# A change to a kernel

A Trainium2 kernel in raw Bass. Each change is traced through the code before it is run; then its result is given, and at the end why.

## The inputs

From the reference program:

~~~python
kernel_name = 'mk_sandwich_d1_jaxref_r8_8b87e7'
~~~

The reference program's inputs, by name, type and shape:

~~~text
L0_attn_hidden_states: float32 [2, 512, 512]
L0_attn_Wq_a: float32 [512, 192]
L0_attn_q_a_ln_w: float32 [192]
L0_attn_Wq_b: float32 [192, 6144]
L0_attn_Wkv_a: float32 [512, 128]
L0_attn_kv_a_ln_w: float32 [64]
L0_attn_Wkv_b: float32 [64, 8192]
L0_attn_Wo: float32 [4096, 512]
L0_ffn_w1q: float32 [1376, 128]
L0_ffn_a1: float32 [2, 512]
L0_ffn_b1: float32 [1376, 2]
L0_ffn_w3q: float32 [1376, 128]
L0_ffn_a3: float32 [2, 512]
L0_ffn_b3: float32 [1376, 2]
L0_ffn_w2q: float32 [512, 344]
L0_ffn_a2: float32 [2, 1376]
L0_ffn_b2: float32 [512, 2]
~~~

## The kernel

This version passes the check below. Parts that the changes do not touch are left out, as marked.

~~~python
import concourse.bass as bass
from concourse import mybir
import numpy as np
F32 = mybir.dt.float32
F32R = mybir.dt.float32r
ALU = mybir.AluOpType
ACT = mybir.ActivationFunctionType
AX = mybir.AxisListType
P = 128
BATCH, SEQ, D = 2, 512, 512
TOK = BATCH * SEQ
TB = TOK // P
QB = SEQ // P
DC = D // P
H, PAIRS = 32, 16
RQ, RKV = 192, 64
NOPE, ROPE, VD = 128, 64, 128
HR = ROPE // 2
LAT = RQ + RKV + ROPE
SCALE = float(NOPE + ROPE) ** -0.5
LN_EPS, RMS_EPS = 1e-5, 1e-6
# ... lines 22 to 35 stand in the diff
FOLD = 4
W2C = HID // FOLD
RT = (W2C + P - 1) // P
RROWS = [min(P, W2C - P * r) for r in range(RT)]
SQA_COLS = 2 * 2 * P + 2 * RKV
SQ_COLS = SQA_COLS + 2 * 2 * ROPE
WT0 = 3
SV_COLS = 2 * RKV + 2 * D
# ... lines 44 to 56 left out
def build(nc, x_d, wa_d, lnw_d, cst_d, kcs_d, sq_d, sv_d, w13_d, bs_d, a13_d, a2_d, w2_d, b2_d, out_d):
# ... lines 58 to 62 left out
    ident = keep.take("ident", [P, P])
    keep_eps = keep.take("eps", [P, 8])
    cst = keep.take("cst", [P, 3 * SEQ + 8])
    ot = keep.take("ot", [P, TB, PAIRS, P])
# ... lines 67 to 69 left out
    sin1 = cst[:, 2 * SEQ:3 * SEQ]
    eps = keep_eps
    eps_ln, eps_rms = eps[:, 0:1], eps[:, 1:2]
# ... lines 73 to 75 left out
    sqa0 = att.take("sqa0", [P, SQA_COLS])
# ... lines 77 to 89 left out
    qswp = att.take("qswp", [P, 2, SEQ])
# ... lines 91 to 96 left out
    sve = Map(nc, att.at - 4 * 4 * QB * SEQ, att.at).take("sve", [P, NE, SV_COLS])
# ... lines 98 to 104 left out
    xa = fir.take("xa", [P, TB, D])
# ... lines 106 to 120 left out
    wt = fi2.take("wt", [P, 2 * P])
# ... lines 122 to 125 left out
    o_s = pro.take("o_s", [P, 2, 2, PAIRS // 2, P], F32R)
# ... lines 127 to 165 left out
    z2 = ff3.take("z2", [P, 2, D])
    yo = ff3.take("yo", [P, 2, D])
    st3 = ff3.take("st3", [P, 2, 16])
    st4 = ff3.take("st4", [P, 2, 6])
    bank = [nc.alloc_psum_tensor(f"bank{i}", [P, 512], F32) for i in range(8)]
# ... lines 171 to 177 left out
        return rsum[:, 4 * QB * (p % 2):4 * QB * (p % 2 + 1)]
    def sum_of(p, k):
        return sums(p)[:, UNITS + k:UNITS + k + 1] if k < UNITS else sums(p + 1)[:, k - UNITS:k - UNITS + 1]
# ... lines 181 to 187 stand in the diff
        return Semaphores((n, nc.alloc_semaphore(f"{phase}_{n}")) for n in words.split())
    f = sems("first", """eps_set table_set stats_made_raw ident_zero ident_made wa_in lnw_in cst_in kcs_in stats_made std_made rstd_made xn_made
# ... lines 190 to 192 left out
    sve_in = [nc.alloc_semaphore(f"sve_in{j}") for j in range(NE)]
    early_out = [nc.alloc_semaphore(f"early_out{j}") for j in range(NE)]
    x_in = [nc.alloc_semaphore(f"x_in{t}") for t in range(TB)]
    a = sems("attention", """sqa_in0 sqa_in1 sqr_in sv_in wt_made wt_moved wq_made wq_hi_made wq_split rope_hi_made rope_lo_made rope_split q_made q_rotated pe_added qt_hi_made qt_split
        s_made s_masked exp_made p_turned p_moved o_made rinv_made r_made r_moved r_out r_in o_scaled
        wvo_made wvo_moved wvo_out""")
    c = sems("projection", """xn2_made wv_in0 wv_in1 wv_in2 wv_copied wv_hi_made wv_split o_hi_made o_split o_used x1_first x1_in w13_in bs_in a13_in
# ... lines 200 to 204 left out
    xb = x_d.rearrange("b (t p) d -> (b t) p d", p=P)
    ob = out_d.rearrange("b (t p) d -> (b t) p d", p=P)
    block = nc.Block()
    with block:
        @block.sync
# ... lines 210 to 226 stand in the diff
                n = 1 if p == PAIRS else 2
                sp.wait_ge(a.r_moved, p + 1)
                sp.dma_start(rinv_d[0:n].rearrange("s h i q -> (s h i) q"), r16[0:n * UNITS]).then_inc(a.r_out, 16)
                sp.wait_ge(a.r_out, 16 * (p + 1))
                for h in range(2):
                    sp.dma_start(rsb[RKV * h:RKV * (h + 1), 0:n, :],
                                 rinv_d[0:n, h].rearrange("s i q -> s (i q)").unsqueeze(0).to_broadcast([RKV, n, SEQ]))\
                      .then_inc(a.r_in, 16)
            def load_rope(w):
                sp.wait_ge(a.rope_split, w)
                sp.dma_start(sqr[:, :], sq_d[w][:, SQA_COLS:]).then_inc(a.sqr_in, 16)
            def load_factors(w):
# ... lines 239 to 242 left out
                sp.dma_start(sqa[w % 2][:, :], sq_d[w][:, 0:SQA_COLS]).then_inc((a.sqa_in0, a.sqa_in1)[w % 2], 16)
            def load_sv(p):
                sp.wait_ge(a.wvo_made, p)
                sp.dma_start(sv[:, :], sv_d[p]).then_inc(a.sv_in, 16)
# ... lines 247 to 266 left out
            for k in range(PAIRS // 2):
# ... lines 268 to 271 left out
                if k == PAIRS // 2 - 1:
                    sp.wait_ge(a.wvo_out, 16 * (PAIRS - NE))
# ... lines 274 to 279 left out
            sp.dma_start(x1[:, 0:2, :], xb[0:2].rearrange("t p d -> p t d")).then_inc(c.x1_first, 16)
            sp.wait_ge(c.wv_split, PAIRS)
            sp.dma_start(a13[:, :, :], a13_d).then_inc(c.a13_in, 16)
            sp.dma_start(x1[:, 2:TB, :], xb[2:TB].rearrange("t p d -> p t d")).then_inc(c.x1_in, 16)
# ... lines 284 to 291 left out
            for t in range(TB):
                for j, cols in enumerate(HALVES[::-1] if t == TB - 1 else (slice(0, D),)):
                    sp.wait_ge(g.out_made, t + 1 + j)
                    sp.dma_start(ob[t][:, cols], yo[:, t % 2, cols]).then_inc(
# ... lines 296 to 300 left out
        def _(pool):
# ... lines 302 to 326 left out
            def body(p, last=False):
                for b in (1,) if last else (1, 0):
                    for h in range(2):
                        gi = 4 * p + (2 if b else 4) + h
                        pool.wait_ge(a.qt_split, gi)
                        add_rotated(gi, h)
                        if b and h == 0 and not last:
                            pool.wait_ge(a.pe_added, gi + 1)
                            rope_lo(p + 1)
                        query_lo(gi, b, h, gi + 1)
            for t in range(3, TB + 3):
                if 0 <= t - 3 < TB:
                    u = t - 3
                    pool.wait_ge(f.krot_parts, 3 * (u + 1))
                    nc.gpsimd.tensor_tensor(kvn[:, u, RKV:P], kra[:, u, :], krb[:, u, :], ALU.add).then_inc(f.kvn_made, 1)
                    pool.wait_ge(f.q_scaled, u + 1)
                    nc.gpsimd.tensor_copy(qn[:, u, RQ:2 * P], qn[:, u, P:RQ]).then_inc(f.q_doubled, 1)
# ... lines 344 to 365 left out
            for hf in range(2):
                for r in range(RT):
                    n = RROWS[r]
                    for k in range(1, FOLD):
                        pool.wait_ge(g.gu_made, 12 * hf + 4 * r + k + 1)
# ... lines 371 to 381 left out
        def _(act):
            def lat_view(t):
                return bank[2 + t % 2]
            def weights_hi(w, first=False):
# ... lines 386 to 389 left out
                pv = absorbed(w)[:, 0:4 * RKV].rearrange("p (k h n) -> p k h n", k=2, h=2)
                nc.scalar.activation(w1_hi[:, :, RKV:P], rope(0), ACT.Copy)
                nc.scalar.activation(w2[:, :, RKV:P], rope(1), ACT.Copy).then_inc(a.rope_hi_made, 1)
                nc.scalar.activation(w1_hi[:, :, 0:RKV], pv[:, 0], ACT.Copy)
# ... lines 394 to 400 stand in the diff
                    act.wait_ge(a.s_made, s_done)
                nc.scalar.activation(qt_hi[:, b, h, P:SEQ], qrot[:, h, P:SEQ], ACT.Copy).then_inc(a.qt_hi_made, 1)
            def exponent(U, k, s_first=False, old=None):
                n = P * (k % QB + 1)
                act.wait_ge(a.s_masked, U + 1)
                if not s_first:
                    act.wait_ge(a.p_turned, U - 3)
                if old is not None:
                    act.wait_ge(a.rinv_made, old)
                nc.scalar.activation(pr[:, k % 4, 0:n], ss[:, RING[k], 0:n], ACT.Exp, bias=negmax[:, k % 8:k % 8 + 1],
                                     scale=-1.0, accum_out=sum_of(U // PU, k)).then_inc(a.exp_made, 1)
            def move_p(U, k, old=None):
                i, h, b = k % QB, k // QB % 2, k // UNITS
                act.wait_ge(a.p_turned, U + 1)
                if old is not None:
                    act.wait_ge(a.o_made, old)
                nc.scalar.activation(pt[:, b, h, 0:i + 1, i * P:(i + 1) * P],
                                     bank[2 + k % 2][:, 0:(i + 1) * P].rearrange("p (j q) -> p j q", q=P),
                                     ACT.Copy).then_inc(a.p_moved, 1)
            def move_r(p):
                n = UNITS if p == PAIRS else 2 * UNITS
                act.wait_ge(a.r_made, p + 1)
                if p < PAIRS:
                    act.wait_ge(a.p_turned, PU * p + UNITS + 1)
                if p:
                    act.wait_ge(a.o_scaled, 2 * p - 1)
                nc.scalar.activation(r16[0:n], bank[2][0:n, 3 * P:], ACT.Copy).then_inc(a.r_moved, 1)
            def split_weights(q):
# ... lines 429 to 441 stand in the diff
                                     scale=cst[:, 3 * SEQ:3 * SEQ + 1]).then_inc(c.lp_hi_made, 1)
            def second_deviation(u):
                act.wait_ge(c.dve_step, 9 * u + 7)
                nc.scalar.activation(st2[:, 8:9], st2[:, 7:8], ACT.Sqrt, bias=eps_ln).then_inc(c.std2_made, 1)
            def normalise_sum(u):
# ... lines 447 to 450 left out
                nc.scalar.activation(xn2[:, :], x1[:, u, :], ACT.Identity, scale=st2[:, 11:12],
                                     bias=st2[:, 12:13]).then_inc(c.xn2_made, 1)
            def move_turned(u):
                act.wait_ge(c.y_turned, u + 1)
# ... lines 455 to 469 stand in the diff
                    if k == (2 if first else 1) and not last:
                        weights_hi(p + 1)
# ... lines 472 to 479 left out
                    if k == 10 and p + NE < PAIRS:
                        act.wait_ge(a.wvo_made, p + NE + 1)
                        if first:
                            act.wait_ge(early_out[NE - 1], 16)
                        else:
                            act.wait_ge(a.wvo_out, 16 * p)
                        nc.scalar.activation(vs[:, :], bank[6][:, :], ACT.Copy).then_inc(a.wvo_moved, 1)
            act.wait_ge(f.eps_set, 1)
            nc.scalar.activation(eps[:, 2:3], eps_ln, ACT.Sqrt).then_inc(f.table_set, 1)
            def deviation(t):
                act.wait_ge(f.stats_made, t + 1)
                nc.scalar.activation(st1[:, t, 8:9], st1[:, t, 7:8], ACT.Sqrt, bias=eps_ln).then_inc(f.std_made, 1)
            def move_early(t):
                for j, b, _ in EARLY[t]:
                    act.wait_ge(a.wvo_made, j + 1)
                    nc.scalar.activation(early[j], bank[b][:, :], ACT.Copy).then_inc(a.wvo_moved, 1)
            def turned_hi(u):
# ... lines 497 to 499 left out
                nc.scalar.activation(xt_hi[:, u % 4, :, :], bank[u % 2][:, :].rearrange("p (c n) -> p c n", c=DC),
                                     ACT.Copy).then_inc(f.xt_hi_made, 1)
            deviation(0)
            for t in range(TB + 4):
                if 0 <= t - 3 < TB:
                    u = t - 3
                    act.wait_ge(f.lat_made, u + 1)
                    nc.scalar.activation(sqj[:, 0, :], lat_view(u)[:, 0:RQ], ACT.Square, scale=RQ ** -0.5,
                                         accum_out=st1[:, u, 10:11]).then_inc(f.squares_summed, 1)
                    nc.scalar.activation(sqj[:, 1, 0:RKV], lat_view(u)[:, RQ:RQ + RKV], ACT.Square, scale=RKV ** -0.5,
                                         accum_out=st1[:, u, 11:12]).then_inc(f.squares_summed, 1)
# ... lines 511 to 517 stand in the diff
                if 0 <= t - 4 < TB:
                    u = t - 4
                    tq = bank[TQ[u % 2]]
                    act.wait_ge(f.qk_turned, u + 1)
                    if u % QB == 0:
                        nc.scalar.activation(kt1[:, u // QB, :], tq[:, 2 * P:3 * P], ACT.Copy).then_inc(f.kt1_made, 1)
                    nc.scalar.activation(ql_hi[:, :, u * P:(u + 1) * P],
                                         tq[:, 0:2 * P].rearrange("p (c n) -> p c n", c=2), ACT.Copy)
                    nc.scalar.activation(kt_hi[:, u * P:(u + 1) * P], tq[:, 2 * P:3 * P], ACT.Copy)\
                      .then_inc(f.qk_hi_made, 1)
                if t == 0:
                    act.wait_ge(f.wa_in, 16)
                    for k in range(DC):
# ... lines 531 to 539 stand in the diff
                if t == TB + 2:
                    nc.scalar.activation(eps[:, 3:4], eps_ln, ACT.Exp)
                    act.wait_ge(early_out[0], 16)
                    exponent(0, 0, True)
            move_early(TB + 2)
            for j in range(1, 4):
# ... lines 546 to 551 stand in the diff
            body(PAIRS - 1, last=True)
            act.wait_ge(a.o_made, 2 * PAIRS - 1)
            split_weights(8)
            split_weights(9)
            split_output(0, 1)
# ... lines 557 to 561 left out
            for t in range(TB + 1):
                if 0 < t < TB:
                    split_output(t, 1)
                if 0 <= t - 1 < TB:
                    u = t - 1
                    act.wait_ge(c.dve_step, 9 * u + 2)
                    nc.scalar.activation(st2[:, 8:9], st2[:, 7:8], ACT.Sqrt, bias=eps_ln).then_inc(c.std1_made, 1)
                    act.wait_ge(c.dve_step, 9 * u + 4)
                    nc.scalar.activation(zb[:, :], bank[product(u)][:, :], ACT.Identity, scale=st2[:, 9:10],
                                         bias=st2[:, 10:11]).then_inc(c.z_made, 1)
# ... lines 572 to 583 left out
                if t in (3, 4):
                    nc.scalar.activation(w13_hi[:, t - 3, :], w13[:, t - 3, :], ACT.Copy).then_inc(g.w_hi_made, 1)
                if t == 2:
                    act.wait_ge(c.o_split, 2)
                    act.wait_ge(c.bs_in, 16)
                    nc.scalar.activation(bs_s[:, :], bs[:, :], ACT.Copy, scale=cst[:, 3 * SEQ + 5:3 * SEQ + 6]).then_inc(g.bs_hi_made, 1)
                if t == 3:
                    act.wait_ge(g.b2_in, 16)
                    nc.scalar.activation(b2_s[:, :], b2[:, :], ACT.Copy).then_inc(g.b2_hi_made, 1)
                if t == 5:
                    act.wait_ge(c.o_split, 10)
                    act.wait_ge(c.xt2_moved, QB)
                    nc.scalar.activation(xf_hi[:, 0:SEQ], xft[:, 0:SEQ], ACT.Copy).then_inc(g.xf_hi_made, 1)
            def down_hi(hf, r):
                n = RROWS[r]
                act.wait_ge(g.fold_added, 3 * (3 * hf + r + 1))
                nc.scalar.activation(fs_hi[0:n, hf, r, :], fs[0:n, hf, r, :], ACT.Copy).then_inc(g.fs_hi_made, 1)
            def lora_down_hi(hf):
                act.wait_ge(g.la_made, RT * (hf + 1))
                nc.scalar.activation(l2[:, hf, :], bank[3][:, :], ACT.Copy, scale=LORA_SCALE).then_inc(g.l2_hi_made, 1)
            for hf in range(2):
                for n in range(12):
                    G, rows = 12 * hf + n, RROWS[n // FOLD]
                    act.wait_ge(g.gate_made, G + 1)
                    if G >= 2:
                        act.wait_ge(g.gu_made, G - 1)
# ... lines 610 to 618 left out
                    if G == 9:
# ... lines 620 to 622 left out
                        nc.scalar.activation(xf_hi[:, SEQ:TOK], xft[:, SEQ:TOK], ACT.Copy).then_inc(g.xf_hi_made, 1)
                    if G == 12:
                        act.wait_ge(g.wd_in, 16)
                        nc.scalar.activation(wd_hi[:, :, :], wd[:, :, :], ACT.Copy).then_inc(g.wd_hi_made, 1)
                    if n in (7, 11):
                        down_hi(hf, n // FOLD - 1)
                    if G == 13:
# ... lines 630 to 644 stand in the diff
            def weights_lo(w):
                dve.wait_ge(a.wq_hi_made, w + 1)
                pv = absorbed(w)[:, 0:4 * RKV].rearrange("p (k h n) -> p k h n", k=2, h=2)
# ... lines 648 to 660 stand in the diff
                    dve.wait_ge(a.s_made, QB * (gi - 2) + 1)
                nc.vector.tensor_tensor(qrot[:, h, :], bank[6 + h][:, :], cos1, ALU.mult).then_inc(a.q_rotated, 1)
            def mask_and_max(U, k, first=False):
# ... lines 664 to 667 left out
                nc.vector.tensor_tensor_reduce(out=ss[:, RING[k], 0:n], in0=bank[k % 2][:, 0:n], in1=mask[:, SEQ - n:SEQ],
                                               scale=-SCALE, scalar=3.4e38, op0=ALU.add, op1=ALU.min,
                                               accum_out=negmax[:, k % 8:k % 8 + 1]).then_inc(a.s_masked, 1)
            def invert(p):
                n = UNITS if p == PAIRS else 2 * UNITS
                dve.wait_ge(a.exp_made, PU * p + n - UNITS if p < PAIRS else PU * PAIRS)
# ... lines 674 to 676 left out
            def scale_o(p, b):
                dve.wait_ge(a.r_in, 32 * (p + b + 1))
                dve.wait_ge(a.o_made, 2 * p + b + 1)
                nc.vector.tensor_tensor(ot[:, b * QB:(b + 1) * QB, p, :],
                                        o_bank(b)[:, :].rearrange("p (t n) -> p t n", t=QB),
                                        rsb[:, 1 - b, :].rearrange("p (t n) -> p t n", t=QB), ALU.mult).then_inc(a.o_scaled, 1)
# ... lines 683 to 692 left out
            def split_output(t, hh):
                dve.wait_ge(c.o_hi_made, 2 * t + hh + 1)
                nc.vector.tensor_tensor(o_s[:, hh, 1, :, :], ot[:, t, 8 * hh:8 * hh + 8, :],
                                        o_s[:, hh, 0, :, :].bitcast(F32), ALU.subtract).then_inc(c.o_split, 1)
# ... lines 697 to 701 left out
            def body(p, first=False, last=False):
                for k in range(PU):
                    n = k + 2
                    if n < PU or not last:
                        mask_and_max(PU * p + n, n % PU)
                    if k == 7:
# ... lines 708 to 714 stand in the diff
                    b, r, gi = (1, k, 4 * p + 2) if k < UNITS else (0, k - UNITS, 4 * p + 4)
                    if k < UNITS or not last:
                        if first and k in (1, 2):
                            rotate_swapped(gi + k - 1, k - 1)
                            if k == 1:
                                rotate_own(gi, 0)
# ... lines 721 to 723 left out
                        elif r == 1:
                            rotate_swapped(gi + 1, 1)
                        elif r in (0, 2) and not (first and k == 0):
                            rotate_own(gi + r // 2, r // 2)
                        if k == 2 and not first and not last:
# ... lines 729 to 738 stand in the diff
            def moments(t):
                dve.wait_ge(x_in[t], 16)
                nc.vector.bn_stats(st1[:, t, 0:6], xa[:, t, :]).then_inc(f.stats_made_raw, 1)
                dve.wait_ge(f.stats_made_raw, t + 1)
                nc.vector.bn_aggr(st1[:, t, 6:8], st1[:, t, 0:6]).then_inc(f.stats_made, 1)
            def normalise(t):
                dve.wait_ge(f.std_made, t + 1)
                nc.vector.reciprocal(st1[:, t, 9:10], st1[:, t, 8:9]).then_inc(f.rstd_made, 1)
                dve.wait_ge(f.rstd_made, t + 1)
                nc.vector.tensor_scalar(xn[:, t, :], xa[:, t, :], st1[:, t, 6:7], st1[:, t, 9:10],
                                        ALU.subtract, ALU.mult).then_inc(f.xn_made, 1)
            def turned_lo(u):
                dve.wait_ge(f.xt_hi_made, u + 1)
                nc.vector.tensor_tensor(xt_lo[:, u % 4, :, :], bank[u % 2][:, :].rearrange("p (c n) -> p c n", c=DC),
# ... lines 753 to 760 stand in the diff
                    if u == 0:
                        dve.wait_ge(f.lnw_in, 16)
# ... lines 763 to 769 left out
                    nc.vector.tensor_tensor(krb[:, u, HR:ROPE], lat[:, RQ + RKV:LAT - HR], kcs[:, q, 1, HR:ROPE],
                                            ALU.mult).then_inc(f.krot_parts, 1)
                    dve.wait_ge(f.rstd_rms_made, u + 1)
                    rq, rc = st1[:, u, 14:15], st1[:, u, 15:16]
                    nc.vector.scalar_tensor_tensor(qn[:, u, 0:RQ], lat[:, 0:RQ], rq, lnw[:, 0:RQ], ALU.mult, ALU.mult)\
                      .then_inc(f.q_scaled, 1)
                    nc.vector.scalar_tensor_tensor(kvn[:, u, 0:RKV], lat[:, RQ:RQ + RKV], rc, lnw[:, RQ:RQ + RKV],
# ... lines 777 to 788 stand in the diff
                    dve.wait_ge(f.qk_hi_made, u + 1)
                    nc.vector.tensor_tensor(ql_lo[:, :, u * P:(u + 1) * P],
# ... lines 791 to 794 left out
                      .then_inc(f.qk_split, 1)
                if t == TB:
# ... lines 797 to 806 stand in the diff
                body(p)
            body(PAIRS - 1, last=True)
            split_weights(8)
            split_weights(9)
            split_output(0, 1)
# ... lines 812 to 816 left out
            def statistics(st, src, sem):
                step(nc.vector.bn_stats(st[:, 0:6], src), sem)
                step(nc.vector.bn_aggr(st[:, 6:8], st[:, 0:6]), sem)
# ... lines 820 to 847 left out
            def split_gate(n):
                r, k = n // FOLD, n % FOLD
                cols = slice(k * W2C + r * P, k * W2C + r * P + RROWS[r])
# ... lines 851 to 858 left out
            for t in range(TB + 1):
# ... lines 860 to 864 left out
                if 0 <= t - 1 < TB:
# ... lines 866 to 872 left out
                    dve.wait_ge(c.z_made, u + 1)
# ... lines 874 to 901 left out
                if t == 3:
                    dve.wait_ge(g.bs_hi_made, 1)
                    nc.vector.scalar_tensor_tensor(bs_s[:, :], bs[:, :], cst[:, 3 * SEQ + 6:3 * SEQ + 7], bs_s[:, :].bitcast(F32),
                                                   ALU.mult, ALU.add).then_inc(g.bs_split, 1)
# ... lines 906 to 909 left out
            def down_lo(hf, r):
                n = RROWS[r]
                dve.wait_ge(g.fs_hi_made, 3 * hf + r + 1)
                nc.vector.tensor_tensor(fs_lo[0:n, hf, r, :], fs[0:n, hf, r, :], fs_hi[0:n, hf, r, :].bitcast(F32),
                                        ALU.subtract).then_inc(g.fs_split, 1)
            def lora_down_lo(hf):
                dve.wait_ge(g.l2_hi_made, hf + 1)
                nc.vector.scalar_tensor_tensor(l2[:, hf, :], bank[3][:, :], cst[:, 3 * SEQ + 2:3 * SEQ + 3],
                                               l2[:, hf, :].bitcast(F32), ALU.mult, ALU.subtract).then_inc(g.l2_split, 1)
            for hf in range(2):
                for n in range(12):
# ... lines 921 to 926 left out
                    nc.vector.tensor_tensor(gu[0:rows, G % 8, :], bank[UP[G % 3]][0:rows, :], sg[0:rows, G % 2, :],
                                            ALU.mult).then_inc(g.gu_made, 1)
# ... lines 929 to 943 left out
                    if n == 8:
                        down_lo(hf, 0)
                    if G == 13:
                        down_lo(0, 1)
                    if G == 14:
# ... lines 949 to 957 stand in the diff
                    dve.wait_ge(g.z_made, u + 1)
                if u >= 2:
# ... lines 960 to 970 stand in the diff
                    for j in range(2):
                        dve.wait_ge(g.y_made, t + 1 + j)
# ... lines 973 to 985 stand in the diff
            dve.wait_ge(g.z_half, 1)
            add_sum(TB - 1, 1)
            add_sum(TB - 1, 0)
        @block.tensor
        def _(pe):
# ... lines 991 to 994 left out
            def absorb_query(w):
                factors = sqa[w % 2]
                pe.wait_ge((a.sqa_in0, a.sqa_in1)[w % 2], 16 * (w // 2 + 1))
                for k in range(2):
                    for h in range(2):
                        last = nc.tensor.matmul(absorbed(w)[:, (2 * k + h) * RKV:(2 * k + h + 1) * RKV],
                                                factors[:, (2 * h + k) * P:(2 * h + k + 1) * P],
                                                factors[:, 4 * P + h * RKV:4 * P + (h + 1) * RKV], start=True, stop=True)
                last.then_inc(a.wq_made, 1)
            def multiply_factors(w):
                factors = sqa[w % 2]
# ... lines 1006 to 1014 stand in the diff
                nc.tensor.transpose(absorbed(w)[:, 0:P], wt[:, 0:P], ident[:, :])
                nc.tensor.transpose(absorbed(w)[:, P:2 * P], wt[:, P:2 * P], ident[:, :]).then_inc(a.wq_made, 1)
            def query(gi, b, h, w=None, first=False):
# ... lines 1018 to 1020 left out
                if not first:
                    pe.wait_ge(a.q_rotated, gi - 1)
# ... lines 1023 to 1026 left out
            def scores(U, k, gi, first=False):
                i, h, b = k % QB, k // QB % 2, k // UNITS
                if i == 0:
                    pe.wait_ge(a.pe_added, gi + 1)
                    if U in (0, UNITS):
                        pe.wait_ge(f.kt1_made, b + 1)
                if i == 1:
                    pe.wait_ge(a.qt_split, gi + 1)
                if not first:
                    pe.wait_ge(a.s_masked, U - 1)
                if i == 0:
                    nc.tensor.matmul(bank[k % 2][:, 0:P], qrot[:, h, 0:P], kt1[:, b, :], start=True, stop=True)\
                      .then_inc(a.s_made, 1)
                    return
                keys = slice(b * SEQ, b * SEQ + (i + 1) * P)
                three(bank[k % 2][:, 0:(i + 1) * P], qt_hi[:, b, h, i * P:(i + 1) * P], qt_lo[:, b, h, i * P:(i + 1) * P],
                      kt_hi[:, keys], kt_lo[:, keys], True, True).then_inc(a.s_made, 1)
            def turn_p(U, k, first=False, r=None):
# ... lines 1045 to 1049 left out
                for j in range(k % QB + 1):
                    last = nc.tensor.transpose(bank[2 + k % 2][:, j * P:(j + 1) * P], pr[:, k % 4, j * P:(j + 1) * P],
                                               ident[:, :])
                last.then_inc(a.p_turned, 1)
# ... lines 1054 to 1060 stand in the diff
                                                pt[:, b, h][:, j, j * P:SEQ], start=(j == 0), stop=(j == QB - 1),
                                                skip_group_check=True)
                last.then_inc(a.o_made, 1)
            def turn_r(p):
                n = UNITS if p == PAIRS else 2 * UNITS
                pe.wait_ge(a.rinv_made, p + 1)
                nc.tensor.transpose(bank[2][0:n, 3 * P:], rinv[:, 0:n], ident[:, :]).then_inc(a.r_made, 1)
            def absorb_output(j, b=XB, w=sv):
                pe.wait_ge(a.sv_in if j >= NE else sve_in[j], 16 * (j - NE + 1) if j >= NE else 16)
# ... lines 1070 to 1073 left out
            def absorb_early(t):
                for j, b, moved in EARLY[t]:
                    if moved:
                        pe.wait_ge(a.wvo_moved, moved)
                    if b == 6:
                        pe.wait_ge(a.wq_split, 1)
                    if b == 2:
                        pe.wait_ge(f.qn_made, TB - 1)
                    absorb_output(j, b, sve[:, j, :])
            def project(t, hh, ks=range(PAIRS // 2)):
                pe.wait_ge(c.o_split, 2 * t + hh + 1)
                if t >= 2 and hh == 0:
                    pe.wait_ge(c.z_made, t - 1)
                for k in ks:
                    q = 8 * hh + k
                    if t == 0:
                        pe.wait_ge(c.wv_split, q + 1)
                    last = three(bank[product(t)][:, :], o_s[:, hh, 0, k, :], o_s[:, hh, 1, k, :],
                                 weight(q, 0), weight(q, 1), q == 0, q == PAIRS - 1)
                if PAIRS // 2 - 1 in ks:
                    last.then_inc(c.o_used, 1)
            def body(p, first=False, last=False):
                for k in range(PU):
                    n = k + 2
                    if n < PU:
                        scores(PU * p + n, n, 4 * p + n // QB)
                    elif not last:
                        scores(PU * p + n, n - PU, 4 * p + 4)
                    if k == 0 and not last:
# ... lines 1103 to 1109 stand in the diff
                            turn_factors(p + 1)
                    if k == 2 and not first:
                        if p + 2 < PAIRS:
                            multiply_factors(p + 2)
                        output(p - 1, 1)
                    if k == 5 and WT0 <= p + 2 < PAIRS:
                        pe.wait_ge(a.wt_moved, p + 2 - WT0 + 1)
# ... lines 1117 to 1127 left out
                    if k == 13 and p + NE < PAIRS:
                        pe.wait_ge(a.wvo_moved, p + NE + 1)
                    if k in (13, 15) and not last:
                        query(4 * p + 6 + k // 15, 1, k // 15)
                    if first and k == 0:
                        pe.wait_ge(a.wvo_moved, NE)
# ... lines 1134 to 1151 left out
            for t in range(TB + 4):
                if 0 <= t - 1 < TB:
# ... lines 1154 to 1156 left out
                        pe.wait_ge(f.xt_split, u - 1)
                    for k in range(DC):
# ... lines 1159 to 1164 stand in the diff
                    pe.wait_ge(f.qn_made, u + 1)
                    pe.wait_ge(f.kvn_made, u + 1)
                    pe.wait_ge(f.q_doubled, u + 1)
# ... lines 1168 to 1171 left out
                    nc.tensor.transpose(tq[:, 2 * P:3 * P], kvn[:, u, :], ident[:, :]).then_inc(f.qk_turned, 1)
                if t == TB:
                    pe.wait_ge(f.qk_split, QB)
                    pe.wait_ge(a.wvo_moved, NE - 1)
                    for h in range(2):
# ... lines 1177 to 1194 stand in the diff
                pe.wait_ge(c.dots_made, u + 1)
                if u:
                    pe.wait_ge(c.xt2_moved, u)
                    pe.wait_ge(c.lp_split, u)
                nc.tensor.transpose(bank[4][:, P:2 * P], fold[:, u % 2, :], ident[:, :])
# ... lines 1200 to 1206 stand in the diff
                project(t, 1, range(4))
                if t >= 2:
                    turn_y(t - 2)
                project(t, 1, range(4, PAIRS // 2))
# ... lines 1211 to 1214 left out
            def gate_or_up(which, G):
                out, cols, tok = hidden(which, G)
                three(out, w13_hi[:, which, cols], w13_lo[:, which, cols], xf_hi[:, tok], xf_lo[:, tok], True, False)
            def low_rank(G):
                for j in range(4):
                    out, cols, tok = hidden(j % 2, G + j // 2)
                    nc.tensor.matmul(out, bs_s[32 * j:32 * j + 32, cols], lx[32 * j:32 * j + 32, tok], start=False, stop=True,
                                     tile_position=(32 * j, 0)).then_inc((g.gate_made, g.up_made)[j % 2], 1)
            def lora_down(hf, r):
                G, rows = 12 * hf + 4 * r, RROWS[r]
                pe.wait_ge(g.a2_in, 16)
                pe.wait_ge(g.gu_made, G + 4)
# ... lines 1227 to 1236 left out
            for hf in range(2):
                for n in range(12):
                    G = 12 * hf + n
# ... lines 1240 to 1244 left out
                    if G == 2:
                        pe.wait_ge(c.z_made, TB)
# ... lines 1247 to 1249 left out
                    if G >= 3:
                        pe.wait_ge(g.gu_made, G - 2)
# ... lines 1252 to 1264 left out
            for t in range(TB):
                if t == 1:
                    lora_down(1, RT - 1)
                hf, q = t // QB, t % QB * P
                pe.wait_ge(g.fs_split, 3 * (hf + 1))
# ... lines 1270 to 1277 stand in the diff
                        three(y_bank(t, j)[:, cols], fs_hi[0:n, hf, r, q:q + P], fs_lo[0:n, hf, r, q:q + P],
                              wd_hi[0:n, r, cols], wd_lo[0:n, r, cols], r == 0, False)
                    nc.tensor.matmul(y_bank(t, j)[:, cols], l2[:, hf, q:q + P], b2_s[:, cols], start=False, stop=True)\
# ... lines 1281 to 1284 left out
    I = {k.removeprefix("L0_"): np.asarray(v) for k, v in inputs.items()}
# ... lines 1286 to 1345 left out
~~~

## The check

Each version is built for the chip and then run in the instruction-level simulator with its race detector on. The run must end, and the outputs must be finite and agree with the reference within bounds. A version can fail by a data race, a semaphore race, a deadlock, NaN or inf, wrong values, a read of memory that it has not written, or a refusal by the build. The simulator fills memory that was never written with NaN and refuses most reads of bytes that still belong to an earlier tile. The race detector takes semaphore waits and drains, with what follows from them, as order. Queue order serves between TensorE's matmuls and transposes, except in the row-tile case below; on another engine it does not order a compute instruction's write after an earlier compute instruction's read, whatever the distance. It also counts as data races, when nothing orders them, two engines on one PSUM bank and 32-partition quadrant, reads included; two matmuls from different row tiles of one tiling mode into one bank and quadrant; and two Pool instructions in which different Q7 cores both read or both write the same 16 partitions, the cores being counted from each operand's start partition. A wait on an engine's compute instruction covers its earlier compute instructions. Most reads of SBUF or PSUM bytes last written under another tensor's name are refused, padding included.

## Change 1, to the kernel above

~~~diff
--- before.py
+++ after.py
@@ -22,14 +22,15 @@
 BIG = 3.0e38
 XB = 5
 GATE, UP = (5, 6, 0), (7, 2, 1)
-YB = (4, 5, 6)
+YB = (4, 5, 6, 7)
 TQ = (XB, 4)
 UNITS = 2 * QB
 RING = (0, 1, 2, 0, 1, 2, 0, 1, 2, 0, 1, 2, 0, 1, 2, 1)
 BACK = [next(d for d in range(1, 17) if RING[k - d] == RING[k]) for k in range(16)]
 PU = BATCH * UNITS
 WARM = 18
-EARLY = {4: ((0, 7, 0),), 5: ((1, 7, 1),), 6: ((2, 7, 2),), 7: ((3, 7, 3), (4, 6, 0)), 10: ((5, 2, 0),)}
+FILL = 6
+EARLY = {2: ((0, 7, 0),), 4: ((1, 7, 1),), 5: ((2, 7, 2),), 6: ((3, 7, 3),), 7: ((4, 6, 0),), 10: ((5, 2, 0),)}
 NE = 6
 WHIGH = PAIRS - 2
 HID, RANK = 1376, 2
@@ -181,7 +182,7 @@
     def o_bank(b):
         return bank[4] if b else bank[XB]
     def y_bank(t, j=0):
-        return bank[UP[0] if j else YB[t % 3]]
+        return bank[UP[1] if j else YB[t % 4]]
     def product(t):
         return t % 2 if t else 6
     def sems(phase, words):
@@ -210,17 +211,19 @@
         def _(sp):
             sp.dma_start(xa[:, 0, :], xb[0]).then_inc(x_in[0], 16)
             sp.dma_start(wa[:, :, :], wa_d).then_inc(f.wa_in, 16)
-            for t in range(1, 4):
+            sp.dma_start(xa[:, 1, :], xb[1]).then_inc(x_in[1], 16)
+            sp.dma_start(sqa0[:, :], sq_d[0][:, 0:SQA_COLS]).then_inc(a.sqa_in0, 16)
+            for t in range(2, 4):
                 sp.dma_start(xa[:, t, :], xb[t]).then_inc(x_in[t], 16)
+            sp.dma_start(sve[:, 0, :], sv_d[0]).then_inc(sve_in[0], 16)
             sp.dma_start(lnw[:, :], lnw_d).then_inc(f.lnw_in, 16)
             sp.dma_start(kcs[:, :, :, :], kcs_d).then_inc(f.kcs_in, 16)
             for t in range(4, TB):
                 sp.dma_start(xa[:, t, :], xb[t]).then_inc(x_in[t], 16)
-            sp.dma_start(sqa0[:, :], sq_d[0][:, 0:SQA_COLS]).then_inc(a.sqa_in0, 16)
             sp.dma_start(sqr[:, :], sq_d[0][:, SQA_COLS:]).then_inc(a.sqr_in, 16)
             sp.dma_start(cst[:, :], cst_d).then_inc(f.cst_in, 16)
             sp.dma_start(sqa1[:, :], sq_d[1][:, 0:SQA_COLS]).then_inc(a.sqa_in1, 16)
-            for j in range(NE):
+            for j in range(1, NE):
                 sp.dma_start(sve[:, j, :], sv_d[j]).then_inc(sve_in[j], 16)
             sp.dma_start(sv[:, :], sv_d[NE]).then_inc(a.sv_in, 16)
             def send_r(p):
@@ -394,7 +397,10 @@
                 nc.scalar.activation(w2[:, :, 0:RKV], pv[:, 1], ACT.Copy).then_inc(a.wq_hi_made, 1)
             def move_factors(w):
                 act.wait_ge(a.wt_made, w - WT0 + 1)
-                nc.scalar.activation(wt[:, :], bank[6][:, 0:2 * P], ACT.Copy).then_inc(a.wt_moved, 1)
+                nc.scalar.activation(wt[:, 0:P], bank[6][:, 0:P], ACT.Copy)
+                nc.scalar.activation(wt[:, P:2 * P].rearrange("p (k n) -> p k n", k=2),
+                                     bank[6][:, P:RQ].unsqueeze(1).to_broadcast([P, 2, RQ - P]), ACT.Copy)\
+                  .then_inc(a.wt_moved, 1)
             def query_hi(gi, b, h, s_done=None):
                 act.wait_ge(a.pe_added, gi + 1)
                 if s_done is not None:
@@ -429,13 +435,15 @@
                 act.wait_ge((c.wv_in0, c.wv_in1, c.wv_in2)[q // 2 % 3], 16 * (q // 6 + 1))
                 nc.scalar.activation(weight(q, 0), wv_raw[:, q // 2 % 3, q % 2, :], ACT.Copy)\
                   .then_inc(c.wv_hi_made, 1)
-            def split_output(t, hh):
+            def split_output(t, hh, heads=(0, 8)):
                 if t:
                     act.wait_ge(c.o_used, 2 * t + hh - 1)
                 if hh:
                     act.wait_ge(a.o_scaled, 2 * PAIRS - (1 if t < QB else 0))
-                nc.scalar.activation(o_s[:, hh, 0, :, :], ot[:, t, 8 * hh:8 * hh + 8, :], ACT.Copy)\
-                  .then_inc(c.o_hi_made, 1)
+                m, n = heads
+                rounded = nc.scalar.activation(o_s[:, hh, 0, m:n, :], ot[:, t, 8 * hh + m:8 * hh + n, :], ACT.Copy)
+                if n == 8:
+                    rounded.then_inc(c.o_hi_made, 1)
             def lora_hi(u):
                 act.wait_ge(c.y_turned, u + 1)
                 nc.scalar.activation(lx[:, u * P:(u + 1) * P], bank[4][:, 0:P], ACT.Copy,
@@ -455,15 +463,18 @@
                 nc.scalar.activation(xft[:, u * P:(u + 1) * P], bank[4][:, P:2 * P], ACT.Copy).then_inc(c.xt2_moved, 1)
             def body(p, first=False, last=False):
                 for k in range(PU):
-                    if last and k == 6:
-                        split_output(0, 0)
+                    if last and k in (3, 5, 7):
+                        split_output(0, 0, {3: (0, 3), 5: (3, 6), 7: (6, 8)}[k])
                     if last and k in (13, 14):
                         split_weights(k - 7)
                     if k == UNITS:
                         move_r(p)
-                    move_p(PU * p + k, k, 2 * p - 1 + k // UNITS if k % UNITS == 0 and not first else None)
+                    if k or not first:
+                        move_p(PU * p + k, k, 2 * p - 1 + k // UNITS if k % UNITS == 0 and not first else None)
                     n = k + 2
-                    if n < PU:
+                    if first and k == 0:
+                        pass
+                    elif n < PU:
                         exponent(PU * p + n, n, first and n < 4, p if n == UNITS and not first else None)
                     elif not last:
                         exponent(PU * p + n, n - PU, False, p if n == PU and not first else None)
@@ -511,7 +522,9 @@
                     act.wait_ge(f.squares_summed, 2 * (u + 1))
                     nc.scalar.activation(st1[:, u, 12:14], st1[:, u, 10:12], ACT.Sqrt, bias=eps_rms)\
                       .then_inc(f.std_rms_made, 1)
-                if 4 <= t - 1 < TB:
+                if 1 <= t < TB:
+                    deviation(t)
+                if t - 1 < TB and t - 1 in EARLY:
                     move_early(t - 1)
                 if 1 <= t - 1 < TB:
                     turned_hi(t - 1)
@@ -531,9 +544,7 @@
                         if k == 2:
                             turned_hi(0)
                         nc.scalar.activation(wa_hi[:, k, :], wa[:, k, :], ACT.Copy).then_inc(f.wa_hi_made, 1)
-                if t + 1 < TB:
-                    deviation(t + 1)
-                if t == 4:
+                if t == 3:
                     weights_hi(0, first=True)
                 if t == TB + 1:
                     query_hi(0, 0, 0)
@@ -546,6 +557,8 @@
                 act.wait_ge(early_out[j], 16)
             exponent(1, 1, True)
             query_hi(1, 0, 1)
+            move_p(0, 0)
+            exponent(2, 2, True)
             body(0, first=True)
             for p in range(1, PAIRS - 1):
                 body(p)
@@ -630,15 +643,19 @@
                         down_hi(0, RT - 1)
                     if G == 14:
                         lora_down_hi(0)
+            def last_deviation(t):
+                act.wait_ge(g.moments_made, t + 1)
+                nc.scalar.activation(st3[:, t % 2, 8:9], st3[:, t % 2, 7:8], ACT.Sqrt, bias=eps_ln)\
+                  .then_inc(g.std_made, 1)
+            last_deviation(0)
             down_hi(1, RT - 1)
             lora_down_hi(1)
             for t in range(TB):
-                act.wait_ge(g.moments_made, t + 1)
-                nc.scalar.activation(st3[:, t % 2, 8:9], st3[:, t % 2, 7:8], ACT.Sqrt, bias=eps_ln)\
-                  .then_inc(g.std_made, 1)
+                if t:
+                    last_deviation(t)
                 act.wait_ge(g.shift_made, t + 1)
                 cols = HALVES[0] if t == TB - 1 else slice(0, D)
-                nc.scalar.activation(z2[:, t % 2, cols], bank[YB[t % 3]][:, cols], ACT.Identity, scale=st3[:, t % 2, 9:10],
+                nc.scalar.activation(z2[:, t % 2, cols], y_bank(t)[:, cols], ACT.Identity, scale=st3[:, t % 2, 9:10],
                                      bias=st3[:, t % 2, 10:11]).then_inc(g.z_made, 1)
         @block.vector
         def _(dve):
@@ -648,13 +665,13 @@
                 nc.vector.tensor_tensor(w1_lo[:, :, 0:RKV], pv[:, 0], w1_hi[:, :, 0:RKV].bitcast(F32), ALU.subtract)
                 nc.vector.tensor_tensor(w2[64:P, :, 0:RKV], pv[64:P, 1], w2[64:P, :, 0:RKV].bitcast(F32), ALU.subtract)\
                   .then_inc(a.wq_split, 1)
-            def rotate_swapped(gi, h, first=False):
+            def rotate_swapped(gi, h, first=False, parts=(0, 1)):
                 dve.wait_ge(a.q_made, gi + 1)
                 if not first:
                     dve.wait_ge(a.pe_added, gi - 1)
-                G = bank[6 + h]
-                nc.vector.tensor_tensor(qswp[64:96, h, :], G[96:128, :], sin1[96:128, :], ALU.mult)
-                nc.vector.tensor_tensor(qswp[96:128, h, :], G[64:96, :], sin1[64:96, :], ALU.mult)
+                for j in parts:
+                    to, of = 64 + 32 * j, 96 - 32 * j
+                    nc.vector.tensor_tensor(qswp[to:to + 32, h, :], bank[6 + h][of:of + 32, :], sin1[of:of + 32, :], ALU.mult)
             def rotate_own(gi, h, first=False):
                 if not first:
                     dve.wait_ge(a.qt_split, gi - 1)
@@ -708,7 +725,7 @@
                         invert(p)
                     if last and k == 15:
                         invert(PAIRS)
-                    if last and k == 7:
+                    if last and k == 8:
                         split_output(0, 0)
                     if last and k >= 8:
                         split_weights(k - 8)
@@ -729,10 +746,10 @@
                             weights_lo(p + 1)
                         if r == 7 and not last:
                             rotate_swapped(gi + 2, 0)
-                    if k == 13 and not first:
+                    if k == 14:
+                        scale_o(p, 0)
+                    if k == 15 and not first:
                         scale_o(p - 1, 1)
-                    if k == (13 if first else 14):
-                        scale_o(p, 0)
             nc.vector.memset(sums(0)[:, 0:UNITS], 1.0)
             nc.vector.memset(eps_ln, LN_EPS)
             nc.vector.memset(eps_rms, RMS_EPS).then_inc(f.eps_set, 1)
@@ -753,8 +770,10 @@
                                         xt_hi[:, u % 4, :, :].bitcast(F32), ALU.subtract).then_inc(f.xt_split, 1)
             moments(0)
             for t in range(TB + 4):
-                if 1 <= t - 2 < TB:
+                if 2 <= t - 2 < TB:
                     turned_lo(t - 2)
+                if t in (TB + 1, TB + 2):
+                    rotate_swapped(1, 1, True, (t - TB - 1,))
                 if 0 <= t - 3 < TB:
                     u = t - 3
                     lat, q = bank[2 + u % 2], u % QB
@@ -777,12 +796,16 @@
                                                    ALU.mult, ALU.mult).then_inc(f.qn_made, 1)
                 if t < TB:
                     normalise(t)
+                if t == 2:
+                    turned_lo(1)
                 if t + 1 < TB:
                     moments(t + 1)
                 if t == 0:
                     turned_lo(0)
-                if t == 5:
+                if t == 7:
                     weights_lo(0)
+                if t == TB + 3:
+                    rotate_own(1, 1, first=True)
                 if 0 <= t - 4 < TB:
                     u = t - 4
                     tq = bank[TQ[u % 2]]
@@ -797,10 +820,9 @@
                     dve.wait_ge(f.cst_in, 16)
                 if t in (TB + 2, TB + 3):
                     mask_and_max(t - TB - 2, t - TB - 2, first=True)
-                if t in (TB, TB + 3):
-                    h = (t - TB) // 3
-                    rotate_swapped(h, h, first=True)
-                    rotate_own(h, h, first=True)
+                if t == TB:
+                    rotate_swapped(0, 0, first=True)
+                    rotate_own(0, 0, first=True)
             dve.wait_ge(early_out[4], 16)
             body(0, first=True)
             for p in range(1, PAIRS - 1):
@@ -949,9 +971,6 @@
                         down_lo(0, 2)
                     if G == 15:
                         lora_down_lo(0)
-            down_lo(1, 1)
-            down_lo(1, 2)
-            lora_down_lo(1)
             def add_sum(u, j=0):
                 cols = HALVES[j] if u == TB - 1 else slice(0, D)
                 if j == 0:
@@ -960,11 +979,11 @@
                     dve.wait_ge((g.out_sent0, g.out_sent1)[u % 2], 16 * (u // 2))
                 nc.vector.tensor_tensor(yo[:, u % 2, cols], x1[:, u, cols], z2[:, u % 2, cols], ALU.add)\
                   .then_inc(g.out_made, 1)
-            for t in range(TB):
+            def last_moments(t):
                 st = st3[:, t % 2, :]
                 if t < TB - 1:
                     dve.wait_ge(g.y_made, t + 1)
-                    nc.vector.bn_stats(st[:, 0:6], bank[YB[t % 3]][:, :]).then_inc(g.moments_raw, 1)
+                    nc.vector.bn_stats(st[:, 0:6], y_bank(t)[:, :]).then_inc(g.moments_raw, 1)
                     dve.wait_ge(g.moments_raw, t + 1)
                     nc.vector.bn_aggr(st[:, 6:8], st[:, 0:6]).then_inc(g.moments_made, 1)
                 else:
@@ -973,13 +992,22 @@
                         nc.vector.bn_stats(st4[:, j, :], y_bank(t, j)[:, HALVES[j]]).then_inc(g.moments_raw, 1)
                     dve.wait_ge(g.moments_raw, t + 2)
                     nc.vector.bn_aggr(st[:, 6:8], st4[:, :, :]).then_inc(g.moments_made, 1)
-                if t:
-                    add_sum(t - 1)
+            def last_scale(t):
+                st = st3[:, t % 2, :]
                 dve.wait_ge(g.std_made, t + 1)
                 nc.vector.reciprocal(st[:, 9:10], st[:, 8:9]).then_inc(g.rstd_made, 1)
                 dve.wait_ge(g.rstd_made, t + 1)
                 nc.vector.tensor_scalar(st[:, 10:11], st[:, 6:7], st[:, 9:10], -1.0, ALU.mult, ALU.mult)\
                   .then_inc(g.shift_made, 1)
+            down_lo(1, 1)
+            last_moments(0)
+            last_scale(0)
+            down_lo(1, 2)
+            lora_down_lo(1)
+            for t in range(1, TB):
+                last_moments(t)
+                add_sum(t - 1)
+                last_scale(t)
             dve.wait_ge(g.shift_made, TB)
             nc.vector.tensor_scalar(z2[:, 1, HALVES[1]], y_bank(TB - 1, 1)[:, HALVES[1]], st3[:, 1, 9:10], st3[:, 1, 10:11],
                                     ALU.mult, ALU.add).then_inc(g.z_half, 1)
@@ -1006,9 +1034,9 @@
                 pe.wait_ge((a.sqa_in0, a.sqa_in1)[w % 2], 16 * (w // 2 + 1))
                 pe.wait_ge(a.q_rotated, 4 * w - 5)
                 for h in range(2):
-                    last = nc.tensor.matmul(bank[6][RKV * h:RKV * (h + 1), 0:2 * P],
+                    last = nc.tensor.matmul(bank[6][RKV * h:RKV * (h + 1), 0:RQ],
                                             factors[:, 4 * P + h * RKV:4 * P + (h + 1) * RKV],
-                                            factors[:, 2 * h * P:2 * (h + 1) * P], start=True, stop=True)
+                                            factors[:, 2 * h * P:2 * h * P + RQ], start=True, stop=True)
                 last.then_inc(a.wt_made, 1)
             def turn_factors(w):
                 pe.wait_ge(a.wt_moved, w - WT0 + 1)
@@ -1054,7 +1082,7 @@
             def output(p, b):
                 pe.wait_ge(a.p_moved, UNITS * (2 * p + b + 1))
                 if p:
-                    pe.wait_ge(a.o_scaled, 2 * p + b - 1)
+                    pe.wait_ge(a.o_scaled, 2 * p - 1)
                 for j in range(QB):
                     for h in range(2):
                         last = nc.tensor.matmul(o_bank(b)[RKV * h:RKV * (h + 1), j * P:SEQ], kvn[:, QB * b + j, 0:RKV],
@@ -1103,7 +1131,7 @@
                         if first:
                             pe.wait_ge(f.qk_split, TB - 1)
                         else:
-                            pe.wait_ge(a.o_scaled, 2 * p - 1)
+                            pe.wait_ge(a.o_scaled, max(1, 2 * p - 2))
                         if p + 1 < WT0:
                             absorb_query(p + 1)
                         else:
@@ -1159,6 +1187,14 @@
                         last = nc.tensor.transpose(bank[u % 2][:, k * P:(k + 1) * P], xn[:, u, k * P:(k + 1) * P],
                                                    ident[:, :])
                     last.then_inc(f.x_turned, 1)
+                if t == 1:
+                    for _ in range(FILL):
+                        nc.tensor.transpose(bank[7][:, 0:P], ident[:, :], ident[:, :])
+                    absorb_query(0)
+                if t == 2:
+                    absorb_early(t)
+                if t == TB + 3:
+                    scores(1, 1, 0, first=True)
                 if 0 <= t - 4 < TB:
                     u = t - 4
                     tq = bank[TQ[u % 2]]
@@ -1177,18 +1213,16 @@
                         query(h, 0, h, 0 if h == 0 else None, first=True)
                 if t == 1 or 1 <= t - 2 < TB:
                     latents(max(t - 2, 0))
-                if t == 4:
-                    absorb_query(0)
                 if 4 <= t < TB:
                     absorb_early(t)
-                if t in (TB + 2, TB + 3):
-                    scores(t - TB - 2, t - TB - 2, 0, first=True)
                 if t == TB + 2:
+                    scores(0, 0, 0, first=True)
                     absorb_early(t)
             body(0, first=True)
             for p in range(1, PAIRS - 1):
                 body(p)
             body(PAIRS - 1, last=True)
+            project(0, 0, (6,))
             output(PAIRS - 1, 1)
             def turn_y(u):
                 pe.wait_ge(c.fold_made, u + 1)
@@ -1200,7 +1234,7 @@
                 nc.tensor.transpose(bank[4][:, 0:P], lt[:, u % 2, :, :].rearrange("p g n -> p (g n)"), ident[:, :]).then_inc(c.y_turned, 1)
             turn_r(PAIRS)
             pe.wait_ge(a.s_masked, PU * PAIRS)
-            project(0, 0, (6, 7))
+            project(0, 0, (7,))
             project(0, 1)
             for t in range(1, TB):
                 project(t, 0)
@@ -1270,8 +1304,10 @@
                 pe.wait_ge(g.l2_split, hf + 1)
                 if t in (1, 2):
                     pe.wait_ge(g.silu_made, 21 + t)
-                if t >= 3:
-                    pe.wait_ge(g.z_made, t - 2)
+                if t == 3:
+                    pe.wait_ge(g.gu_made, 22)
+                if t >= 4:
+                    pe.wait_ge(g.z_made, t - 3)
                 for j, cols in enumerate(HALVES if t == TB - 1 else (slice(0, D),)):
                     for r in range(RT):
                         n = RROWS[r]
~~~

### Trace

1. Hunks, in order.
- YB gains bank 7; FILL; EARLY moves `(0,7,0)` to t=2 and shifts the others.
- `y_bank` now uses `YB[t % 4]`, and bank 2 for j=1.
- SP loads: sqa0 and sve[0] go earlier, and the sve loop starts at 1.
- ACT `move_factors` copies 0:P and a doubled P:RQ into wt.
- ACT `split_output` takes a head range, called at k=3,5,7 of the last body; `move_p(0,0)` and `exponent(2,2)` leave the first body.
- ACT `deviation(t)`, `move_early` and `weights_hi` move; `last_deviation(0)` goes before `down_hi(1, RT-1)`.
- DVE `rotate_swapped` takes parts; `split_output(0,0)` moves to k=8; `scale_o(p,0)` to k=14 and `scale_o(p-1,1)` to k=15.
- DVE `turned_lo(1)`, `weights_lo(0)` and the first rotations move; the last phase becomes `last_moments` / `last_scale`.
- PE `multiply_factors` is RQ wide; the `output` wait on o_scaled becomes `2*p - 1`; the body k=0 wait becomes `max(1, 2*p - 2)`.
- PE has fill transposes, `absorb_query(0)` at t=1, `scores(1,1)` at TB+3, `project(0,0,(6,))` before `output(PAIRS-1,1)`; y waits change.

2. y banks. G=21 uses gate 5 and up 7, G=22 uses 6 and 2, G=23 uses 0 and 1. t=1 on bank 5 waits silu_made 22, t=2 on bank 6 waits 23, and t=3 on bank 7 waits gu_made 22, the read made for G=21. t=4 waits z_made 1, the reader of bank 4 at t=0; t=7 waits 4, the reader of bank 7 at t=3. For j=1 on bank 2, G=22 was read by gu 23, which fs_split 6 follows through the fold. Closed.

3. Can the last phase lock? DVE `down_lo(1,1)` waits fs_hi_made 5, given by ACT at n=11, before `last_deviation(0)`. `last_moments(0)` waits y_made 1; PE t=0 asks only for fs_split 3 and l2_split 1. ACT then signals std_made 1, and DVE goes on to `down_lo(1,2)`. PE t=1 does `lora_down(1, RT-1)` with no z wait, so la_made 6 can come. For st3, `last_scale(t)` follows `add_sum(t-1)`, hence z_made t, so the old 9:11 were already read. No cycle. What st3 overlays is left out.

4. Start-up order. ACT t=2 has `deviation(2)`, which needs `moments(2)` from DVE t=1, then `turned_hi(1)`. DVE t=2 has `normalise(2)` (std_made 3), then `turned_lo(1)` (xt_hi_made 2), then `moments(3)`. ACT t=3 needs moments(3). This advances. EARLY at 7 waits wq_split 1, from DVE `weights_lo(0)` at t=7, whose own wait is on ACT `weights_hi` at t=3. No return edge shows.

5. First scores. PE TB+3 `scores(1,1)` waits qt work through qt_split 1; DVE masks U=1 at TB+3 in its own order. ACT does `exponent(1,1)`, `query_hi`, `move_p(0,0)`, `exponent(2,2)`. `move_p(0,0)` needs p_turned 1, whose exp_made 1 exists already. `exponent(2,2)` needs s_masked 3 from DVE body k=0. The body skips exactly those two. Counts stay whole.

6. wt. bank 6 columns 0:RQ (192) are written; ACT reads 0:P and P:RQ, 64 columns repeated twice, giving columns P:2P. Every one of the 256 wt columns is written before `turn_factors`. Legal and complete.

7. The o_scaled count under the new DVE order. Body 0: (0,0)=1. Body 1: (1,0)=2, (0,1)=3. Body p: (p,0)=2p, (p-1,1)=2p+1. Body 15: (15,0)=30, (14,1)=31. Finally (15,1)=32.
- `move_r(p)` waits 2p-1, which is (p-2,1), with (p-1,0) at 2p-2 before it. Both readers of the previous reciprocals in rsb are done. Holds.
- Body k=0 waits 2p-2 = (p-1,0), the reader of bank 5; for p=1 it waits 1. Holds.
- `split_output` with hh=1 and t<QB waits 31, beyond 30. Holds.

8. `output(p, 0)` overwrites bank 5, where the o of pair p-1 is last read by scale_o(p-1,0) = 2p-2 (1 for p=1). Its wait 2p-1 suffices for that read.

9. `output(p, 1)` overwrites bank 4, last read by `scale_o(p-1,1)` = 2p+1. The wait is `a.o_scaled, 2*p - 1`, that is (p-2,1). Is there another order? In a middle trip output(p,1) runs in PE body p+1 at k=2, after `scores(PU*(p+1)+4, ...)`, which waits s_masked 16p+19. That increment is the mask of U=16p+18, issued by DVE in body p+1 at k=0, after body p's k=15 `scale_o(p-1, 1)`. A wait on an engine's compute instruction covers its earlier compute instructions, so p=1..14 is ordered by that route.

10. The last trip, p=15, runs after the bodies. It needs o_scaled 31 (`scale_o(14,1)`, DVE body 15, k=15) and waits for 29. Other routes:
- Scores: in the last body they end at n=15, k=13, with s_masked at most 254.
- p_moved 256: ACT up to move_p(255), whose p_turned 256 rests on the exponents, hence on s_masked 256, DVE k=13. ACT's `move_r(15)` asks only for o_scaled 29.
- `project(0, 0, (6,))` waits c.wv_split 7. DVE `split_weights(k - 8)` gives 7 at k=14, before that trip's scale_o(15,0) and a whole trip before k=15.
- c.o_split 1 comes from k=8.
- rinv_made 17 (k=15 `invert(PAIRS)`) is waited for only in `turn_r(PAIRS)`, after the output. s_masked 256 is also waited for afterwards.

11. Could left-out lines close it? `turn_p` and PE body lines 1117-1127 are not printed. A wait there would have to name an increment of DVE k=15 or later, or another engine's increment that follows a wait for one; in the last body DVE's are rinv_made 17, wv_split 8 or o_scaled 31. The first two have printed consumers (`turn_r(PAIRS)`, `project(0,0,(7,))`) after the output; the old body had no use for o_scaled 31. So the route looks absent.

12. Effect: DVE reads bank 4 (all 128 partitions, o of pair 14) in `scale_o(14,1)` while PE may write `o_bank(1)` for pair 15, with start=True. The previous wait, 2p+b-1=30, meant (14,1) in the old order; reordering moved it to 31 and the wait went down. The Trainium skill's PSUM page says that a TensorE write beside a VectorE read of one bank and quadrant is a collision that hardware does not arbitrate. The detector counts it too.

13. Weighing. The start-up, y banks, wt width and reciprocal reuse hold on the printed lines. The fault is the missing order between `scale_o(14,1)` and `output(15,1)` on bank 4. Wrong values could follow, but the detector should report the unordered pair first. The forecast is a data race; the remaining doubt is the unprinted PE waits.

Verdict before the run: it fails with a data race (chance of passing: 13 in 100).

### Result

The version failed with a data race.

~~~text
PsumBankConflict: PSUM bank conflict (core 0): PE WRITE(bank4) and the earlier DVE READ(bank4) both use PSUM bank 4, partitions 0-31, and nothing orders them: the earlier instruction is DVE instruction #906 and engine PE is only synchronized with DVE instructions through #902.
Prior Instruction I-4612 : DVE TensorTensor wait:S[attention_o_made]>=30 out=[dt.float32@ot_52_set+9984:[[16384, 128], [2048, 4], [1, 128]]] in=[dt.float32@bank4_set:[[512, 128], [1, 512]], dt.float32@rsb_71_set:[[1024, 128], [1, 512]]] op=AluOpType.mult  update:S[attention_o_scaled]++1
Current Instruction I-8665 :  PE Matmult wait:S[attention_o_scaled]>=29 out=[dt.float32@bank4_set:[[512, 64], [1, 512]]] in=[dt.float32@pt_72_set+4096:[[8192, 128], [1, 512]], dt.float32@kvn_62_set+512:[[1024, 128], [1, 64]]] start_tensor_calc=True stop_tensor_calc=False tile_size=(128, 64) tile_position=(0, 0) 
~~~

## Trying a fix

Step 10 found it: the message's DVE read of bank4 is `scale_o(14, 1)`, increment 31, and the PE write is `output(15, 1)`, waiting for 29. The repair must count increment 2p+1 when b=1; b=0 keeps 2p-1, and no other printed o_scaled wait falls short.

~~~diff
--- before.py
+++ after.py
@@ -1083,5 +1083,5 @@
                 pe.wait_ge(a.p_moved, UNITS * (2 * p + b + 1))
                 if p:
-                    pe.wait_ge(a.o_scaled, 2 * p - 1)
+                    pe.wait_ge(a.o_scaled, 2 * (p + b) - 1)
                 for j in range(QB):
                     for h in range(2):
~~~

For b=1 the wait becomes 2p+1, exactly `scale_o(p-1, 1)`. In the last trip that scale needs o_made 30 and the reciprocals of `move_r(15)`, none of which rests on `output(15, 1)`, so no cycle shows. Middle trips already had this order through the masks. What remains is a second fault hidden behind the first, likeliest in overlays of the earlier `split_output` pieces or the last phase, whose maps are left out. Chance of passing: 85 in 100.

The patched version passed the check.

The run confirms the cure on the simulator; the patched version was not run on a chip. For p=1 to 14 the raised wait names an order that the masks already gave; only the last trip gains one, giving up overlap of `output(15, 1)` with `scale_o(14, 1)`. A wait raised for p=15 alone would also do (not run). The remaining hunks passed together; none is proven alone.

## Why change 1 failed

Two engines that use one PSUM bank and quadrant need an order between them, reads included; the check says so, and the Trainium skill's PSUM page states the same collision. Before the change `scale_o(14, 1)` gave 30 and the wait `2 * p + b - 1` was 30. A chip would be exposed too: a collision, or pair 14's output overwritten before it is read.

The trace in hindsight. The forecast was right, by the real cause. Step 10 decided it, with the counts of step 7 and the middle-trip route of step 9.

Step 1 is false where it says `(0,7,0)` moves "and shifts the others": only three of them move, `(1,7,1)` from 5 to 4, `(2,7,2)` from 6 to 5 and `(3,7,3)` from 7 to 6, while `(4,6,0)` stays at 7 and `(5,2,0)` at 10.

Step 11 rested on left-out PE lines, and step 5 on the left-out `turn_p` waits. The first result settles step 11: no unseen wait covers DVE #906. Step 11 is false where it names rinv_made 17 and wv_split 8 as increments that could close the route: at k=15 DVE issues `invert(PAIRS)` and `split_weights(7)` before `scale_o(14, 1)`, so a wait on either would not cover that read. Of the three increments it names, only o_scaled 31 does. The patched version passes with the other hunks kept, so no second fault was shown.

To carry over. When calls that increment one semaphore are reordered or its waits are changed, recount for each wait which value the access that it must cover now gives, and check the last trip separately, because the order that later trips supply ends there.
